# A change to a kernel

A Trainium2 kernel in raw Bass. Each change is traced through the code before it is run; then its result is given, and at the end why.

## The inputs

The reference program's inputs, by name, type and shape:

~~~text
L0_attn_x: float32 [32, 256, 128]
L0_attn_Wq: float32 [128, 128]
L0_attn_bq: float32 [128]
L0_attn_Wk: float32 [128, 128]
L0_attn_bk: float32 [128]
L0_attn_Wv: float32 [128, 128]
L0_attn_bv: float32 [128]
L0_attn_Wo: float32 [128, 128]
L0_attn_bo: float32 [128]
L0_attn_prior_lambda: float32 []
L0_ffn_gate_w: float32 [12, 128]
L0_ffn_expert_bias: float32 [12]
L0_ffn_w1: float32 [8, 256, 128]
L0_ffn_w2: float32 [8, 128, 256]
~~~

## The kernel

This version passes the check below. Parts that the changes do not touch are left out, as marked.

~~~python
from contextlib import ExitStack
import concourse.bass as bass
from concourse import mybir
F32 = mybir.dt.float32
F32R = mybir.dt.float32r
BF16 = mybir.dt.bfloat16
I32 = mybir.dt.int32
ALU = mybir.AluOpType
ACT = mybir.ActivationFunctionType
AX = mybir.AxisListType
P = 128
def wait(eng, sem, value):
    if not (isinstance(value, int) and value <= 0):
        eng.wait_ge(sem, value)
def alone(eng, waits_met):
    eng.sem_inc(waits_met, 1)
def bc(ap, axis, n):
    ap = ap.unsqueeze(axis)
    shape = list(ap.shape)
    shape[axis] = n
    return ap.broadcast_to(shape)
def build(nc, x, wq, bq, wk, bk, wv, bv, wo, bo, lam, gate, ebias, w1, w2, ident, tri, prior, out, reach):
    N, D = x.shape
    E = gate.shape[1]
    FE = w1.shape[1] // 256
    L = prior.shape[0]
    H, HD = 16, 8
    TILES = N // P
    NBATCH = N // L
    G, J = 4, 4
    KT = L // P
    QSCALE = float(HD) ** -0.5
# ... lines 33 to 123 left out
    assert D == P and FE * 256 == w1.shape[1] and KT == 2 and G * J == H and E == 12 and FE == 8
    ROOM = {q: (CAP[q], NTH[q] % 2) for q in ROUTED}
    xg_all = {(n, i): nc.dram_tensor(f"xg{n}_{i}", (n * GS, 2 * D), BF16).ap() for n, i in sorted(set(ROOM.values()))}
    yg_all = {(n, i): nc.dram_tensor(f"yg{n}_{i}", (n * GS + 16, D), F32).ap() for n, i in sorted(set(ROOM.values()))}
    kq_kept = nc.dram_tensor("kq_kept", (P, 4, L), BF16).ap()
    PARTS = {room: {ROOM[3]: 2, ROOM[4]: 5}.get(room, 1) for room in ROOM.values()}
    xg = {q: xg_all[ROOM[q]] for q in ROUTED}
    yg = {q: yg_all[ROOM[q]] for q in ROUTED}
    with ExitStack() as ctx:
        def sb(name, shape, dt=F32):
            return ctx.enter_context(nc.sbuf_tensor(name, shape, dt))
        def sem(name):
            return ctx.enter_context(nc.semaphore(name))
        x_all = sb("x_all", [P, TILES * D])
        big = sb("big", [P, 2 * YB * D])
        w1_f = big[:, 0:FE * 256].rearrange("p (e f) -> p e f", f=256)
        y_back = big[:].rearrange("p (t c d) -> p t c d", c=2, d=D)
# ... lines 141 to 149 left out
        zeros = sb("zeros", [P, 2 * D], BF16)
# ... lines 151 to 157 left out
        xn = sb("xn", [P, XB, D])
        xs = sb("xs", [P, 2, TS, 2 * D], BF16)
# ... lines 160 to 201 left out
        y_rows = sb("y_rows", [P, RY, 2, D])
        wstage = sb("wstage", [P, 4, P])
        wq_s = sb("wq_s", [P, P])
        wq_hi = sb("wq_hi", [P, P], BF16)
        wq_lo = sb("wq_lo", [P, P], BF16)
        wk_hi = sb("wk_hi", [P, P], BF16)
        wk_lo = sb("wk_lo", [P, P], BF16)
        wv_hi = sb("wv_hi", [P, P], BF16)
# ... lines 210 to 216 stand in the diff
        thirds_f = sb("thirds_f", [96, 32])
        thirds = sb("thirds", [96, 32], BF16)
        a_stats = sb("a_stats", [P, KT, 6])
        a_meanvar = sb("a_meanvar", [P, KT, 2])
        a_var_eps = sb("a_var_eps", [P, KT])
        a_rstd = sb("a_rstd", [P, KT])
        a_xn = sb("a_xn", [P, KT, D])
        a_xt_hi = sb("a_xt_hi", [P, L], BF16)
# ... lines 225 to 230 left out
        v_op = sb("v_op", [P, 2, KT, H // 2, 3, 16])
        row_max = sb("row_max", [P, 2, 2, KT, J])
        max_cols = sb("max_cols", [P, 2, 2, KT, J, 32], BF16)
        ot_sb = sb("ot_sb", [P, 2, L])
        rden = sb("rden", [P, KT, H])
        o_n = sb("o_n", [P, KT, D])
        o_t = sb("o_t", [P, L])
        bias_parts = sb("bias_parts", [P, 3, D], BF16)
        three_rows = sb("three_rows", [P, P], BF16)
        banks = ctx.enter_context(nc.psum_tensor("banks", [P, 8, 512], F32))
        x_in = [sem(f"x_in{s}") for s in range(HALF)]
        consts_in, w1_in, w2_in, gate_in, attn_in = (
            sem("consts_in"), sem("w1_in"), sem("w2_in"), sem("gate_in"), sem("attn_in"))
        zero_in = {k: sem(f"zero_in{k[0]}_{k[1]}") for k in xg_all}
        out_stored = sem("out_stored")
        pool_set, dve_set, pool_split, ffn_ready, tri_ready, attn_ready, attn_pool_ready = (
            sem("pool_set"), sem("dve_set"), sem("pool_split"), sem("ffn_ready"), sem("tri_ready"), sem("attn_ready"),
# ... lines 248 to 253 stand in the diff
            "step gap_ready tanh_ready weights_ready chosen_ready ranked_done ranks_read "
            "owners_ready slots_ready zero_ready zero_added low_ready mix_ready").split()}
        C = {n: sem(f"c_{n}") for n in (
            "up_done h_ready down_done y_ready").split()}
        scattered = [sem(f"scattered{i}") for i in range(2)]
        cols_in = [sem(f"cols_in{i}") for i in range(RX // 2)]
        y_out = [sem(f"y_out{i}") for i in range(RY // 2)]
        gathered = [sem(f"gathered{t}") for t in range(YB)]
        kq_in = [sem(f"kq_in{i}") for i in range(2)]
        kq_out = sem("kq_out")
        combined, dense_added = sem("combined"), sem("dense_added")
        A = {n: sem(f"a_{n}") for n in (
            "stats_done var_ready rstd_ready rstd_step norm_step xn_ready xn_turned xt_hi_ready xt_ready "
            "kq_done kq_hi_ready kq_ready v_done v_ready "
# ... lines 268 to 273 left out
        def tile_cols(t, n=1):
            return x_all[:, bass.ds(t * D, n * D)]
        block = ctx.enter_context(nc.Block())
        @block.sync
        def _(sp):
            x_tiles = x.rearrange("(n p) d -> p n d", p=P)
            xv = x_all[:].rearrange("p (n d) -> p n d", d=D)
            def load_x(q):
                t0, nt = SEG[q]
                sp.dma_start(xv[:, t0:t0 + nt, :], x_tiles[:, t0:t0 + nt, :]).then_inc(x_in[q], 16)
            def clear(n, i, part=0):
                rows = xg_all[n, i].rearrange("(n p) c -> p n c", p=P)
                k = 2 * n // PARTS[n, i]
                sp.dma_start(rows[:, part * k:part * k + k, :], bc(zeros[:], 1, k)).then_inc(zero_in[n, i], 16)
                if part:
                    return
                sp.dma_start(yg_all[n, i][n * GS:n * GS + 16, :], zeros[0:16, :].bitcast(F32)).then_inc(zero_in[n, i], 16)
            load_x(0)
            sp.dma_start(ident_f[:], ident).then_inc(consts_in, 16)
            sp.dma_start(tri_f[:], tri).then_inc(consts_in, 16)
            sp.dma_start(gate_t[:], gate).then_inc(gate_in, 16)
            sp.dma_start(ebias_b[:], ebias.broadcast_to([P, E])).then_inc(gate_in, 16)
            load_x(1)
            sp.dma_start(big[:, 0:FE * 256], w1).then_inc(w1_in, 16)
            sp.dma_start(w_all[:].bitcast(F32).rearrange("p (e f) -> p e f", e=FE)[:, :, 256:512],
                         w2.rearrange("p (e f) -> p e f", e=FE)).then_inc(w2_in, 16)
            for n, w in enumerate((wq, wk, wv, wo)):
# ... lines 301 to 307 stand in the diff
                sp.dma_start(band[32 * r:32 * r + 32, :],
                             prior[L // 2 - 32:L // 2, L // 2 - 32 - reach:L // 2 + reach]).then_inc(attn_in, 16)
            load_x(2)
            sp.wait_ge(pool_set, 1)
            clear(*ROOM[0])
            clear(*ROOM[2])
            def load_cols(q, g):
                pair = (EB[q] + g) // 2
                both = min(2, groups[q] - g)
                if g == 0:
                    sp.wait_ge(scattered[NTH[q] % 2], landed(q))
                if pair >= RX // 2:
                    sp.wait_ge(C["up_done"], LAST[pair - RX // 2])
                sp.dma_start_transpose(x_cols[:, pair % (RX // 2), :, 0:both * GS],
                                       xg[q][g * GS:(g + both) * GS, :]).then_inc(cols_in[pair % (RX // 2)], 16)
            def store_y(q, g):
                m = EB[q] + g
                both = min(2, groups[q] - g)
                if g == 0:
                    used = [i for i in ROUTED if i < q and ROOM[i] == ROOM[q]]
                    wait(sp, combined, TE[used[-1]] if used else 0)
                wait(sp, C["y_ready"], GB[q] + g + both)
                rows = yg[q][g * GS:(g + both) * GS, :]
                sp.dma_start(rows.rearrange("(a p j) d -> p a (j d)", a=both, p=P),
                             y_rows[:, m % RY:m % RY + both].rearrange("p a j d -> p a (j d)")
                             ).then_inc(y_out[m // 2 % (RY // 2)], 16)
            def store_out(q):
                t0, nt = SEG[q]
                if q in DENSE:
                    sp.wait_ge(dense_added, DE[q])
                else:
                    sp.wait_ge(combined, TE[q])
                sp.dma_start(out_tiles[:, t0:t0 + nt, :], xv[:, t0:t0 + nt, :]).then_inc(out_stored, 16)
# ... lines 341 to 354 left out
            def keep_rows(b):
                sp.wait_ge(A["kq_hi_ready"], b + 1)
                sp.wait_ge(A["kq_ready"], b + 1)
                wait(sp, kq_in[(b - 1) % 2], 96 * ((b - 1) // 2 + 1))
                for part, rows in enumerate((kq_hi, kq_lo)):
                    sp.dma_start(kq_kept[:, 2 * part:2 * part + 2, :], rows[:]).then_inc(kq_out, 16)
            def operand_row(b, i):
                if i == 0:
                    sp.wait_ge(kq_out, 32 * (b + 1))
                    wait(sp, A["shift_ready"], 2 * (b - 1))
                if i == 3:
                    wait(sp, A["st_done"], 16 * (b - 1))
                dst, which, part = ((q_in, 0, (0, 1, 0)), (k_op, 1, (0, 0, 1)))[i // 3]
                sp.dma_start(
# ... lines 369 to 374 left out
            for b in range(-1, NBATCH - 2):
# ... lines 376 to 388 left out
            experts(5, RX, NBATCH - 1)
# ... lines 390 to 396 left out
            sp.wait_ge(out_stored, 16 * (NSEG - HALF))
        U, Y, GR, GD, TF = (0, 1), (2, 3), 4, 5, 7
        ST, MX, PV, M = (0, 1), (2, 3, 4), 5, (6, 7)
        RB, RK = 6, 0
        @block.tensor
        def _(pe):
            def turn_tokens(q, k):
# ... lines 404 to 407 left out
                for t in range(t1 - t0):
                    mm = pe.transpose(banks[:, TF, bass.ts(t, P)], xn[:, (OFF[q] + t0 + t) % XB, :], ident_f[:])
                mm.then_inc(R["xn_turned"], 1)
            def gate_logits(q, k):
# ... lines 412 to 415 left out
                if q == 7:
                    pe.wait_ge(A["ot_ready"], NBATCH)
                t0, t1 = chunk(q, k)
                for t in range(t1 - t0):
                    mm = pe.matmul(banks[:, GD if q in DENSE else GR, bass.ts(t0 + t, E)], xt_f[:, m % 2, bass.ts(t, P)], gate_t[:],
                                   start=True, stop=True)
                mm.then_inc(R["gate_done"], 1)
            def count_ranks(q):
# ... lines 424 to 427 left out
                pe.matmul(banks[:, RB, RK:RK + nt * E], tri_h[:], chosen[:, 0:nt * E], start=True, stop=False,
                          skip_group_check=True)
                for k in range(1, nt + 1):
                    mm = pe.matmul(banks[:, RB, RK + k * E:RK + (nt + 1) * E], ones_h[:],
# ... lines 432 to 454 left out
            def up(q, g, e):
# ... lines 456 to 459 left out
                hi, lo = (x_cols[:, m // 2 % (RX // 2), part, bass.ts(m % 2, GS)] for part in range(2))
                first_layer(n, hi, lo, e)
            def first_layer(n, hi, lo, e):
                for c in range(2):
                    o = banks[:, U[n % 2], bass.ts(c, GS)]
                    w_hi = w_all[:, bass.ds(e + c * P, P)]
                    w_lo = w_all[:, bass.ds(e + 256 + c * P, P)]
# ... lines 467 to 470 left out
            def dense_up(q, g):
# ... lines 472 to 475 left out
                first_layer(n, xd_hi[:, bass.ts(g // FE, GS)], xd_lo[:, bass.ts(g // FE, GS)], g % FE * WE)
# ... lines 477 to 486 left out
            def down(q, g, e):
# ... lines 488 to 492 left out
                for c in range(2):
                    w = w_all[:, bass.ds(e + 512 + 2 * c * P, 2 * P)].bitcast(F32)
                    for j in range(2):
                        o = banks[:, Y[m // 2 % 2], bass.ts(2 * (m % 2) + j, P)]
                        mm = pe.matmul(o, h_f[:, n % 4, bass.ds(c * GS + j * P, P)], w, start=c == 0 and j == 0,
# ... lines 498 to 502 left out
            def experts(q, nxt=None, b=None, held=None):
# ... lines 504 to 507 left out
                for g in range(ng + 2):
# ... lines 509 to 514 left out
                    if 2 <= g < ng + 2:
                        down(q, g - 2, held.pop(g - 2))
                    for what, i in at.get(g, ()):
                        if what == "turn":
                            turn_tokens(nxt, i)
                        if what == "gate":
                            gate_logits(nxt, i)
                        if what == "ranks":
                            count_ranks(nxt)
# ... lines 524 to 529 stand in the diff
                        project(0)
                    if q == 0 and g == 8:
                        pe.wait_ge(R["xtf_ready"], K0[3])
                        values(0)
                    if q == 0 and g == 15:
                        turn_tokens_of(1)
                    if q == 0 and g == 17:
                        project(1)
            def banks_left(b):
                pe.wait_ge(A["max_done"], 16 * b + 10 if b < NBATCH else 16 * b)
                wait(pe, A["ot_ready"], b - 1)
                wait(pe, A["shift_ready"], 2 * b + 1 if b < NBATCH else 2 * b)
# ... lines 542 to 550 left out
            def turn_tokens_of(b):
# ... lines 552 to 554 left out
                for t in range(KT):
                    mm = pe.transpose(banks[:, M[0], bass.ts(t, P)], a_xn[:, t, :], ident_f[:])
                mm.then_inc(A["xn_turned"], 1)
            def project(b):
                wait(pe, A["xt_ready"], b + 1)
                for which, w_hi, w_lo in ((0, wq_hi, wq_lo), (1, wk_hi, wk_lo)):
                    o = banks[:, M[0], bass.ts(which, L)]
                    pe.matmul(o, w_hi[:], a_xt_hi[:], start=True, stop=False)
                    pe.matmul(o, w_hi[:], a_xt_lo[:], start=False, stop=False)
                    pe.matmul(o.rearrange("p (t c) -> p t c", t=KT), bias_parts[:, which, :], bc(three_rows[:], 1, KT),
                              start=False, stop=False)
                    mm = pe.matmul(o, w_lo[:], a_xt_hi[:], start=False, stop=True)
                mm.then_inc(A["kq_done"], 1)
            def values(b):
# ... lines 569 to 575 stand in the diff
                mm.then_inc(A["v_done"], 1)
            def raw_half(rb, par, v, k):
                gp, qt, j = raw_tile(v)
                r, g = 32 * j, 2 * gp + k
                return pe.matmul(banks[:, MX[(16 * rb + v) % 3], bass.ts(k, L)],
                                 q_in[r:r + 32, par, g, bass.ts(qt, P)], k_op[r:r + 32, par, g, :],
                                 start=k == 0, stop=True, skip_group_check=True)
            def score_half(b, par, u, k):
                gp, kt, j = u // 8, u % 8 // 4, u % 4
                r, g = 32 * j, 2 * gp + k
                return pe.matmul(banks[:, ST[u % 2], bass.ts(k, L)], k_op[r:r + 32, par, g, bass.ts(kt, P)],
# ... lines 587 to 602 left out
            def add_band(bank, tile, r):
# ... lines 604 to 606 left out
                return pe.matmul(banks[32 * r:32 * r + 32, bank, :].rearrange("p (k c) -> p k c", k=2)[:, :, c0:c1],
                                 thirds[:], bc(band_parts[:, first:first + c1 - c0], 1, 2),
# ... lines 609 to 619 left out
            def weighted(b, par, w):
                gp, kt, k = w // 4, w % 4 // 2, w % 2
                wait(pe, A["exp_done"], 16 * b + 4 * (w // 2) + 4)
                if w == 0:
                    wait(pe, A["v_ready"], b + 1)
                    wait(pe, A["ot_ready"], b)
                for j in range(J):
                    v = v_op[:, par, kt, J * k + j].rearrange("p s c -> p (s c)")[:, bass.ds(16 * gp, 32)]
                    mm = pe.matmul(banks[32 * j:32 * j + 32, PV, bass.ts(k, L)], v,
                                   probs[:, w // 2 % 2, j, bass.ts(k, L)],
                                   start=w == 0, stop=gp == 1 and kt == 1, skip_group_check=True)
                mm.then_inc(A["pv_done"], 1)
            def turn_cols(b, par, gp):
                wait(pe, A["cols_ready"], 2 * b + gp + 1)
                o = banks[:, M[1], :].bitcast(BF16)
                for k in range(2):
                    for qt in range(KT):
                        mm = pe.transpose(o[:, bass.ts(2 * k + qt, P)],
                                          max_cols[:, gp, k, qt].rearrange("p j c -> p (j c)"), ident_h[:])
                mm.then_inc(A["cols_turned"], 1)
            def turn(b, par, ahead=True, main=True, behind=True, then=None, held=None):
                nxt = 1 - par
                for s in range(8):
                    rb, rpar, v = (b, par, 2 * s + 10) if s < 3 else (b + 1, nxt, 2 * s - 6)
                    raws = main if s < 3 else ahead
# ... lines 645 to 647 left out
                    if raws:
                        prior_to_raws(rb, v)
                    if s == 7 and then:
                        pe.wait_ge(A["exp_done"], 16 * b + 15 + GB[then] % 2)
                        up(then, 0, held[0])
                    if s == 0:
                        if behind:
                            weighted(b - 1, nxt, 6)
# ... lines 656 to 672 stand in the diff
                    if s == 4:
                        if main:
# ... lines 675 to 680 stand in the diff
                                for k in range(2):
                                    mm = pe.transpose(banks[:, M[1], bass.ts(2 * qt + k, P)],
                                                      ot_sb[:, k, bass.ts(qt, P)], ident_f[:])
                            mm.then_inc(A["ot_turned"], 1)
                    if s == 5:
                        if main:
                            weighted(b, par, 3)
                        if behind:
                            wait(pe, A["o_ready"], b)
                            for t in range(KT):
                                mm = pe.transpose(banks[:, M[1], bass.ts(t, P)], o_n[:, t, :], ident_f[:])
                            mm.then_inc(A["on_turned"], 1)
                    if s == 6:
                        if main:
                            weighted(b, par, 4)
                        if behind:
                            wait(pe, A["o_ready2"], b)
                            wait(pe, A["kq_ready"], min(b + 3, NBATCH))
                            wait(pe, A["x_added"], b - 1)
                            for t in range(KT):
                                o = banks[:, M[0], bass.ts(t, P)]
                                pe.matmul(o, three_rows[:], bias_parts[:, 2, :], start=True, stop=False)
                                mm = pe.matmul(o, o_t[:, bass.ts(t, P)], wstage[:, 3, :], start=False, stop=True)
                            mm.then_inc(A["proj_done"], 1)
                    if s == 7:
                        if ahead:
                            wait(pe, A["o_ready2"], b)
                            wait(pe, A["v_ready"], b + 2)
# ... lines 709 to 724 left out
            for b in range(1, NBATCH):
# ... lines 726 to 731 left out
                turn(b, b % 2, ahead=b < NBATCH - 1, then=then, held=held)
            turn(NBATCH, 0, ahead=False, main=False)
# ... lines 734 to 736 left out
        def _(act):
            def token_cols(q, k):
# ... lines 739 to 745 left out
                turned = banks[:, TF, 0:(t1 - t0) * P]
                if q not in DENSE:
                    act.activation(xt_f[:, m % 2, 0:(t1 - t0) * P], turned, ACT.Copy).then_inc(R["xtf_ready"], 1)
# ... lines 749 to 751 left out
                act.activation(xt_f[:, m % 2, 0:(t1 - t0) * P], turned, ACT.Copy)
                act.activation(xd_hi[:, t0 * P:t1 * P], turned, ACT.Copy).then_inc(R["xtf_ready"], 1)
# ... lines 754 to 765 left out
            def add_zero_expert(q, t):
                wait(act, R["zero_ready"], q + 1)
# ... lines 768 to 772 left out
            def silu(q, g):
# ... lines 774 to 776 left out
                u, f = banks[:, U[n % 2], :], h_f[:, n % 4, :]
# ... lines 778 to 791 left out
            def take_y(q, g):
# ... lines 793 to 800 left out
                act.activation(y_rows[:, first % RY:first % RY + both].rearrange("p a j d -> p (a j d)"),
                               banks[:, Y[m // 2 % 2], 0:both * GS], ACT.Copy).then_inc(C["y_ready"], both)
            def experts(q, nxt=None, zero=()):
                ng = groups[q]
                at = plan(nxt)
                for g in range(ng + 2):
# ... lines 807 to 811 left out
                    if 2 <= g < ng + 2:
                        take_y(q, g - 2)
                    for what, i in at.get(g, ()):
                        if what == "turn":
                            token_cols(nxt, i)
                        if what == "weigh":
                            weigh(nxt)
                    if q == 0 and g == 4:
                        token_cols_of(0)
# ... lines 821 to 826 stand in the diff
                        high_part(1)
            wv4 = w_all[:].rearrange("p (e c) -> p e c", c=WE)
            def high_weights():
                act.wait_ge(w1_in, 16)
                act.activation(wv4[:, :, 0:256], w1_f, ACT.Copy).then_inc(high_ready, 1)
            route(0)
            def token_cols_of(b):
# ... lines 834 to 839 stand in the diff
                act.activation(kq_hi[:].rearrange("p w c -> p (w c)"), banks[:, M[0], :],
                               ACT.Copy).then_inc(A["kq_hi_ready"], 1)
            def turn(b, par, ahead=True, main=True, behind=True, zero=None):
                for s in range(8):
                    if s == 2 and behind:
                        wait(act, A["pv_done"], 8 * b)
                        wait(act, A["ot_turned"], b - 1)
                        act.activation(ot_sb[:].rearrange("p k c -> p (k c)"),
                                       banks[:, PV, :], ACT.Copy).then_inc(A["ot_ready"], 1)
                    for u in (2 * s, 2 * s + 1):
                        if main:
                            four = u // 4
                            wait(act, A["st_done"], 16 * b + u + 1)
                            wait(act, A["pv_done"], 8 * b + 2 * four - 2)
                            act.activation(probs[:, four % 2, u % 4, :], banks[:, ST[u % 2], :],
                                           ACT.Exp).then_inc(A["exp_done"], 1)
                    if zero:
# ... lines 857 to 862 stand in the diff
                        high_part(b + 2)
                    if s == 5 and behind:
                        wait(act, A["on_turned"], b)
                        wait(act, A["proj_done"], b - 1)
                        act.activation(o_t[:], banks[:, M[1], 0:L], ACT.Copy).then_inc(A["o_ready2"], 1)
            dense_experts(1, [(0, t) for t in range(tiles[0])])
            route(2)
            experts(0)
            turn(-1, 1, main=False, behind=False, zero=ZERO[-1])
            turn(0, 0, behind=False)
            for b in range(1, NBATCH):
                if b in PHASES:
                    experts(*PHASES[b])
                turn(b, b % 2, ahead=b < NBATCH - 1, zero=ZERO.get(b))
            turn(NBATCH, 0, ahead=False, main=False)
# ... lines 878 to 880 left out
        def _(pool):
# ... lines 882 to 894 left out
            pool.memset(v_op[:], 0.0).then_inc(pool_set, 1)
            pool.wait_ge(pool_set, 3)
            pool.memset(v_op[:, :, :, :, 0:3:2, HD:HD + 1], 1.0)
            def token_root(q, h):
                pool.wait_ge(R["aggr_done"], H0[q] + h + 1)
                half = slice(OFF[q] + 8 * h, OFF[q] + min(8 * h + 8, SEG[q][1]))
                pool.tensor_scalar(var_eps[:, half], meanvar[:, half, 1], EPS, 1.0, ALU.add,
# ... lines 902 to 911 left out
            def scatter_rows(q, t0, t1, paced=None):
# ... lines 913 to 918 left out
                for t in range(t0, t1):
                    for c in range(2):
                        pace(paced, c)
                        pool.indirect_dma_start(
                            xg[q], bass.IndirectOffsetOnAxis(slots[:, q % 4, c, t:t + 1], 0),
                            xs[:, NTH[q] % 2, t, :], None, bounds_check=CAP[q] * GS - 1,
                            oob_is_err=False).then_inc(scattered[NTH[q] % 2], 16)
            def gather_rows(q, t0, t1, paced=None):
# ... lines 927 to 930 left out
                for t in range(t0, t1):
                    for c in range(2):
                        pace(paced, c)
                        i = (TB[q] + t) % YB
                        pool.indirect_dma_start(
                            y_back[:, i, c, :], None, yg[q],
                            bass.IndirectOffsetOnAxis(slots[:, q % 4, c, t:t + 1], 0)).then_inc(gathered[i], 16)
            def attention_constants():
# ... lines 939 to 946 left out
                pool.wait_ge(attn_in, 192)
                done(pool.tensor_scalar(wq_s[:], wstage[:, 0, :], QSCALE, 1.0, ALU.mult, ALU.mult))
                split(wq_hi[:], wq_lo[:], wq_s[:])
                split(wk_hi[:], wk_lo[:], wstage[:, 1, :])
                split(wv_hi[:], wv_lo[:], wstage[:, 2, :]).then_inc(attn_pool_ready, 1)
            def root(S, b, n, ve, rs, mv):
                wait(pool, S["var_ready"], b + 1)
                alone(pool, waits_met)
                pool.tensor_scalar(ve[:], mv[:, :, 1], EPS, 1.0, ALU.add, ALU.mult).then_inc(S["rstd_step"], 1)
# ... lines 956 to 958 left out
            def norm_apply(S, b, tile0, n, mv, rs, dst):
                wait(pool, S["var_ready"], b + 1)
                wait(pool, S["xn_turned"], b)
                pool.tensor_tensor(dst[:], tile_cols(tile0, n).rearrange("p (t d) -> p t d", d=D),
                                   bc(mv[:, :, 0], 2, D), ALU.subtract).then_inc(S["norm_step"], 1)
                wait(pool, S["norm_step"], b + 1)
                wait(pool, S["rstd_ready"], b + 1)
                pool.tensor_tensor(dst[:], dst[:], bc(rs[:], 2, D), ALU.mult).then_inc(S["xn_ready"], 1)
            def batch_norm(b):
                if b >= KT + 1:
                    pool.wait_ge(A["cols_ready"], 2 * (b - 2) + 1)
                root(A, b, KT, a_var_eps, a_rstd, a_meanvar)
                norm_apply(A, b, KT * b, KT, a_meanvar, a_rstd, a_xn)
            def spread(rows, q, t0, t1, b, steps, first=0):
                n = 2 * (t1 - t0)
                normed = b + (first > 5)
                for t in range(t0, t1):
                    at = [first + (2 * (t - t0) + c) * steps // n for c in range(2)]
                    if normed * 8 + 6 <= b * 8 + at[0] and normed + 3 < NBATCH:
# ... lines 978 to 982 left out
                if normed * 8 + 6 <= b * 8 + first + steps and normed + 3 < NBATCH:
# ... lines 984 to 1055 left out
        def _(dve):
# ... lines 1057 to 1078 left out
            def token_stats(q, k):
# ... lines 1080 to 1082 left out
                if k == 0 and q >= HALF:
                    dve.wait_ge(A["x_added"], (t0 + SEG[q][1]) // KT)
# ... lines 1085 to 1101 left out
            def token_split(q, k):
# ... lines 1103 to 1107 left out
                dve.tensor_copy(xs[:, NTH[q] % 2, four, 0:D], xn[:, r0:r0 + t1 - t0, :]).then_inc(R["hi_done"], 1)
                dve.wait_ge(R["hi_done"], KB[q] + k + 1)
                dve.tensor_tensor(xs[:, NTH[q] % 2, four, D:2 * D], xn[:, r0:r0 + t1 - t0, :], xs[:, NTH[q] % 2, four, 0:D],
# ... lines 1111 to 1114 left out
            def best_expert(q):
                nt = SEG[q][1]
                dve.wait_ge(R["gate_done"], K0[q + 1])
                link(dve.tensor_tensor(logits[:, 0:nt], banks[:, GD if q in DENSE else GR, 0:nt * E].rearrange("p (t e) -> p t e", e=E),
                                       bc(ebias_b[:], 1, nt), ALU.add))
                link(dve.tensor_reduce(top0[:, 0:nt], logits[:, 0:nt], AX.X, ALU.max))
                link(dve.tensor_tensor(eq[:, 0:nt], logits[:, 0:nt], bc(top0[:, 0:nt], 2, E), ALU.is_equal))
            def best_once(q):
                nt = SEG[q][1]
                link(dve.tensor_tensor(ranked[:, 0:nt], eq[:, 0:nt], bc(rank[:], 1, nt), ALU.mult))
                link(dve.tensor_reduce(first0[:, 0:nt], ranked[:, 0:nt], AX.X, ALU.max))
                link(dve.tensor_tensor(hot0[:, 0:nt], bc(rank[:], 1, nt), bc(first0[:, 0:nt], 2, E), ALU.is_equal))
# ... lines 1127 to 1129 left out
            def next_expert(q):
                nt = SEG[q][1]
                link(dve.scalar_tensor_tensor(masked[:, 0:nt], hot0[:, 0:nt], LOWEST, logits[:, 0:nt], ALU.mult, ALU.add))
# ... lines 1133 to 1135 left out
            def next_once(q):
                nt = SEG[q][1]
                link(dve.tensor_tensor(eq[:, 0:nt], masked[:, 0:nt], bc(top1[:, 0:nt], 2, E), ALU.is_equal))
                link(dve.tensor_tensor(ranked[:, 0:nt], eq[:, 0:nt], bc(rank[:], 1, nt), ALU.mult))
                link(dve.tensor_reduce(first1[:, 0:nt], ranked[:, 0:nt], AX.X, ALU.max))
                link(dve.tensor_tensor(hot1[:, 0:nt], bc(rank[:], 1, nt), bc(first1[:, 0:nt], 2, E), ALU.is_equal))
# ... lines 1142 to 1144 left out
                dve.tensor_tensor(chosen[:, 0:nt * E].rearrange("p (t e) -> p t e", e=E), hot0[:, 0:nt], hot1[:, 0:nt],
                                  ALU.add).then_inc(R["chosen_ready"], 1)
# ... lines 1147 to 1149 left out
            def weights(q):
                nt = SEG[q][1]
                dve.wait_ge(R["tanh_ready"], q + 1)
                dve.tensor_scalar(wts[:, q % 4, 0, 0:nt], tanh_gap[:, 0:nt], 0.25, 0.25, ALU.mult, ALU.add)
                dve.tensor_scalar(wts[:, q % 4, 1, 0:nt], tanh_gap[:, 0:nt], -0.25, 0.25, ALU.mult,
                                  ALU.add).then_inc(R["weights_ready"], 1)
# ... lines 1156 to 1159 left out
                link(dve.tensor_tensor(w_zero[:, 0:nt], z0[:, 0:nt], z1[:, 0:nt], ALU.add))
                wait(dve, R["zero_added"], ZE[q - 2] if q >= 2 else 0)
                link(dve.tensor_tensor(z_gain[:, 0:nt], w_zero[:, 0:nt], rstd[:, OFF[q]:OFF[q] + nt], ALU.mult))
                dve.tensor_scalar(z_scale[:, q % 2, 0:nt], z_gain[:, 0:nt], 1.0, None, ALU.add)
                dve.scalar_tensor_tensor(z_bias[:, q % 2, 0:nt], z_gain[:, 0:nt], -1.0, meanvar[:, OFF[q]:OFF[q] + nt, 0], ALU.mult,
                                         ALU.mult).then_inc(R["zero_ready"], 1)
            def expert_bases(q):
                nt = SEG[q][1]
                dve.wait_ge(R["ranked_done"], NTH[q] + 1)
                counts = banks[:, RB, RK + nt * E:RK + nt * E + FE]
                link(dve.tensor_scalar(n_shift[:], counts, 1.0 / GS, (GS - 1.0) / GS - 0.5 + 0.5 / GS,
                                       ALU.mult, ALU.add))
                link(dve.tensor_scalar(n_round[:], n_shift[:], MAGIC, None, ALU.add))
                link(dve.tensor_scalar(scan0[:, 4:], n_round[:], -MAGIC, float(GS), ALU.add, ALU.mult))
                link(dve.tensor_tensor(scan1[:, 4:], scan0[:, 4:], scan0[:, 3:3 + FE], ALU.add))
                link(dve.tensor_tensor(scan2[:, 4:], scan1[:, 4:], scan1[:, 2:2 + FE], ALU.add))
                link(dve.tensor_tensor(ends[:], scan2[:, 4:], scan2[:, 0:FE], ALU.add))
                dve.tensor_tensor(past[:], bc(first_slot[0:1, :], 2, FE), bc(ends[0:1, :], 1, NG), ALU.is_ge)
                link(dve.tensor_tensor(base[:, 0:FE], ends[:], scan0[:, 4:], ALU.subtract))
            def slot_owners(q):
                link(dve.tensor_reduce(owner_f[:], past[:], AX.X, ALU.add))
# ... lines 1181 to 1183 left out
                dve.tensor_tensor(slot_e[:, 0:nt], banks[:, RB, RK:RK + nt * E].rearrange("p (t e) -> p t e", e=E),
                                  bc(base[:], 1, nt), ALU.add).then_inc(R["ranks_read"], 1)
            def slot_picks(q):
# ... lines 1187 to 1190 left out
                dve.tensor_reduce(slot0[:, 0:nt], pick0[:, 0:nt], AX.X, ALU.add)
                link(dve.tensor_reduce(slot1[:, 0:nt], pick1[:, 0:nt], AX.X, ALU.add))
# ... lines 1193 to 1226 left out
            def mixture(q):
                nt = tiles[q]
                dve.tensor_tensor(pick0[:, 0:nt], hot0[:, 0:nt], bc(wts[:, q % 4, 0, 0:nt], 2, E), ALU.mult)
                link(dve.tensor_tensor(pick1[:, 0:nt], hot1[:, 0:nt], bc(wts[:, q % 4, 1, 0:nt], 2, E), ALU.mult))
                dve.tensor_tensor(mix[:, 0:nt], pick0[:, 0:nt], pick1[:, 0:nt], ALU.add).then_inc(R["mix_ready"], 1)
                dve.wait_ge(R["mix_ready"], DENSE.index(q) + 1)
            def dense_sums(q, g):
# ... lines 1234 to 1238 left out
                for i in range(2):
                    for j in range(2):
                        t = g // FE * 2 + j
                        xt = tile_cols(SEG[q][0] + t)
                        y = dve.scalar_tensor_tensor(xt, banks[:, Y[m // 2 % 2], bass.ts(2 * i + j, P)],
                                                     mix[:, t, (g + i) % FE:(g + i) % FE + 1], xt, ALU.mult, ALU.add)
# ... lines 1245 to 1259 left out
            def combine(q, t):
# ... lines 1261 to 1264 left out
                link(dve.scalar_tensor_tensor(xt, y_back[:, n % YB, 0, :], wts[:, q % 4, 0, t:t + 1], xt,
                                              ALU.mult, ALU.add))
                dve.scalar_tensor_tensor(xt, y_back[:, n % YB, 1, :], wts[:, q % 4, 1, t:t + 1], xt,
                                         ALU.mult, ALU.add).then_inc(combined, 1)
            def experts(q, nxt=None):
# ... lines 1270 to 1273 left out
                for g in range(max(ng, *at, 0) + 1):
                    for what, i in at.get(g, ()):
# ... lines 1276 to 1294 left out
                            weights(nxt)
                        if what == "bases":
                            expert_bases(nxt)
                        if what == "slots" and not fine:
                            token_slots(nxt)
                        if what == "slots" and fine:
                            (slot_owners, slot_picks)[i](nxt)
                        if what == "low":
                            dense_low(nxt, i)
# ... lines 1304 to 1310 stand in the diff
                        token_low(0)
# ... lines 1312 to 1321 stand in the diff
                        low_part_of(1)
                    if q == 6 and g in between:
                        combine(5, between.index(g))
                    if q == 6 and g < 2:
                        combine(4, 24 + 2 * g)
                        combine(4, 25 + 2 * g)
                    if q == 5 and 3 <= g < 27 and g % 2 == 1:
                        combine(4, (g - 3) // 2)
            n = [0]
            def done(ins):
                n[0] += 1
                ins.then_inc(dve_set, 1)
                dve.wait_ge(dve_set, n[0])
            def key_constants():
                iv = ident_f[:].rearrange("p (j c) -> p j c", c=32)
                done(dve.tensor_reduce(k_rows[:, 0:1], iv[:, :, 3:8:4], AX.XY, ALU.add))
                dve.tensor_copy(k_op[:].rearrange("p b g c -> p (b g c)"),
                                k_rows[:, 0:1].broadcast_to([P, 2 * G * L]))
            def bias_constants():
# ... lines 1341 to 1346 stand in the diff
                    dve.memset(three_rows[r:r + 1, :], 1.0)
                done(dve.tensor_tensor(bias_rows[:], bias_rows[:], bias_parts[:], ALU.subtract))
                dve.tensor_copy(bias_parts[32:33], bias_rows[32:33])
                done(dve.tensor_copy(bias_parts[64:65], bias_rows[64:65]))
                dve.tensor_tensor(bias_parts[64:65], bias_rows[64:65], bias_parts[64:65],
                                  ALU.subtract).then_inc(bias_ready, 1)
            def band_constants():
                done(dve.tensor_scalar(band[:], band[:], lam_b[0:96, 0:1], None, ALU.mult))
                done(dve.tensor_copy(band_parts[:], band[:]))
# ... lines 1356 to 1365 left out
            def batch_stats(b):
                norm_stats(A, b, KT * b, KT, a_stats, a_meanvar)
            def batch_moments(b):
                norm_moments(A, b, KT, a_stats, a_meanvar)
            def maxima(b, v):
# ... lines 1371 to 1374 left out
                dve.tensor_reduce(row_max[:, gp, :, qt, j], banks[:, MX[(16 * b + v) % 3], :].rearrange("p (k c) -> p k c", k=2),
# ... lines 1376 to 1381 left out
                hi, lo = mc[:, :, :, 3], mc[:, :, :, 7]
                dve.tensor_scalar(hi, rm, -1.0, None, ALU.mult).then_inc(A["max_step"], 1)
                wait(dve, A["max_step"], 2 * b + gp + 1)
                dve.scalar_tensor_tensor(lo, rm, -1.0, hi, ALU.mult, ALU.subtract).then_inc(A["cols_ready"], 1)
            def merge(b, par, gp):
                wait(dve, A["cols_turned"], 2 * b + gp + 1)
                dve.wait_ge(kq_in[par], 96 * (b // 2 + 1))
                wait(dve, A["st_done"], 16 * b - 8 + 8 * gp)
                two = slice(2 * gp, 2 * gp + 2)
# ... lines 1391 to 1402 stand in the diff
            def low_part_of(b):
                wait(dve, A["kq_hi_ready"], b + 1)
                dve.tensor_tensor(kq_lo[:].rearrange("p w c -> p (w c)"), banks[:, M[0], :],
                                  kq_hi[:].rearrange("p w c -> p (w c)"), ALU.subtract).then_inc(A["kq_ready"], 1)
            def turn(b, par, ahead=True, main=True, behind=True):
                nxt = 1 - par
                for s in range(8):
                    rb, v = (b, 2 * s + 10) if s < 3 else (b + 1, 2 * s - 6)
                    raws = main if s < 3 else ahead
                    if raws:
                        maxima(rb, v)
                    if s == 4 and 0 <= b < NBATCH - 2:
                        low_part_of(b + 2)
                    if s == 6 and 3 <= b + 3 < NBATCH:
                        batch_moments(b + 3)
                    if s == 3 and main:
                        merge(b, par, 1)
                    if s == 7 and ahead:
                        merge(b + 1, nxt, 0)
                    if raws:
                        maxima(rb, v + 1)
                    if s == 2 and main:
# ... lines 1425 to 1432 stand in the diff
                        ov = banks[:, M[1], :].rearrange("p (q h c) -> p q h c", q=KT, c=16)
                        dve.reciprocal(rden[:], ov[:, :, :, HD]).then_inc(A["rden_step"], 1)
                        wait(dve, A["rden_step"], b)
                        dve.tensor_tensor(o_n[:].rearrange("p q (h d) -> p q h d", d=HD), ov[:, :, :, 0:HD],
                                          bc(rden[:], 3, HD), ALU.mult).then_inc(A["o_ready"], 1)
                    if s == 5 and 3 <= b + 3 < NBATCH:
                        batch_stats(b + 3)
                    if s == 0 and b == 0:
# ... lines 1441 to 1444 left out
                    if s == 6 and ahead:
                        columns(b + 1, 0)
                    if s == 7 and behind:
                        wait(dve, A["proj_done"], b)
                        wait(dve, A["x_added"], b - 1)
                        xt = tile_cols(KT * (b - 1), KT)
                        dve.tensor_tensor(xt, banks[:, M[0], 0:KT * D], xt,
                                          ALU.add).then_inc(A["x_added"], 1)
# ... lines 1453 to 1479 left out
            for b in range(1, NBATCH):
                if b in PHASES:
                    experts(*PHASES[b])
                turn(b, b % 2, ahead=b < NBATCH - 1)
            turn(NBATCH, 0, ahead=False, main=False)
# ... lines 1485 to 1488 left out
def kernel(**inputs):
# ... lines 1490 to 1492 left out
    def f32(name):
        return np.asarray(inputs[name])
    x = f32("L0_attn_x")
    B, L, D = x.shape
    w1, w2 = f32("L0_ffn_w1"), f32("L0_ffn_w2")
    FE, F, _ = w1.shape
    def in_pairs(w, axis):
        rest = w.shape[1 - axis]
        heads = (2, 8, 8) + (rest,) if axis == 0 else (rest,) + (2, 8, 8)
        return np.swapaxes(w.reshape(heads), axis, axis + 1).reshape(w.shape)
    pos = np.arange(L, dtype=np.float32)
    dist = np.abs(pos[:, None] - pos[None, :])
    prior = np.zeros_like(dist)
    for period, weight, sigma in ((1.0, 0.8, 0.5), (30.0, 0.4, 2.0)):
        prior = prior + np.float32(weight) * np.exp(-(dist - np.float32(period)) ** 2 / np.float32(2.0 * sigma ** 2))
    arrays = {
# ... lines 1509 to 1515 stand in the diff
        "ebias": f32("L0_ffn_expert_bias").reshape(1, -1),
        "w1": w1.transpose(2, 0, 1).reshape(D, FE * F),
        "w2": w2.transpose(0, 2, 1).reshape(FE * F // 128, 128, D).transpose(1, 0, 2).reshape(128, -1),
        "ident": np.eye(128, dtype=np.float32),
        "tri": np.triu(np.ones((128, 128), dtype=np.float32), 1),
        "prior": prior.astype(np.float32),
    }
    arrays = {k: np.ascontiguousarray(v) for k, v in arrays.items()}
# ... lines 1524 to 1526 left out
    out = nc.dram_tensor("out", (B * L, D), F32, kind="ExternalOutput").ap()
# ... lines 1528 to 1530 left out
    return r.results[0]["out"].reshape(B, L, D)
~~~

## The check

Each version is built for the chip and then run in the instruction-level simulator with its race detector on. The run must end, and the outputs must be finite and agree with the reference within bounds. A version can fail by a data race, a semaphore race, a deadlock, NaN or inf, wrong values, a read of memory that it has not written, or a refusal by the build. The simulator fills memory that was never written with NaN and refuses most reads of bytes that still belong to an earlier tile.

## Change 1, to the kernel above

~~~diff
--- before.py
+++ after.py
@@ -210,7 +210,8 @@
         wv_lo = sb("wv_lo", [P, P], BF16)
         bias_rows = sb("bias_rows", [P, 3, D])
         k_rows = sb("k_rows", [P, 2])
-        bv_b = sb("bv_b", [P, D])
+        bv_col = sb("bv_col", [P, 1])
+        bv_cols = sb("bv_cols", [P, P])
         lam_b = sb("lam_b", [P, 1])
         band = sb("band", [96, WIDE])
         band_parts = sb("band_parts", [96, WIDE], BF16)
@@ -248,6 +249,7 @@
             sem("attn_pool_ready"))
         high_ready = sem("high_ready")
         bias_ready = sem("bias_ready")
+        bv_ready, bv_through = sem("bv_ready"), sem("bv_through")
         waits_met = sem("waits_met")
         R = {n: sem(f"r_{n}") for n in (
             "stats_done aggr_done eps_added rstd_done xn_ready xn_turned xtf_ready gate_done hi_done split_done "
@@ -301,7 +303,7 @@
                 sp.dma_start(wstage[:, n, :], w).then_inc(attn_in, 16)
             sp.dma_start(bias_rows[:, 0, :], bq.broadcast_to([P, D])).then_inc(attn_in, 16)
             sp.dma_start(bias_rows[:, 1, :], bk.broadcast_to([P, D])).then_inc(attn_in, 16)
-            sp.dma_start(bv_b[:], bv.broadcast_to([P, D])).then_inc(attn_in, 16)
+            sp.dma_start(bv_col[:], bv).then_inc(attn_in, 16)
             sp.dma_start(bias_rows[:, 2, :], bo.broadcast_to([P, D])).then_inc(attn_in, 16)
             sp.dma_start(lam_b[:], lam.broadcast_to([P, 1])).then_inc(attn_in, 16)
             for r in range(3):
@@ -524,6 +526,10 @@
                     if q == 0 and g == 4:
                         pe.wait_ge(R["ranks_read"], NTH[2] + 1)
                         turn_tokens_of(0)
+                        pe.wait_ge(bv_ready, 1)
+                        pe.wait_ge(R["zero_ready"], 2)
+                        pe.matmul(banks[:, PV, 0:P], bv_cols[:], wstage[:, 3, :], start=True,
+                                  stop=True).then_inc(bv_through, 1)
                     if q == 0 and g == 6:
                         pe.wait_ge(attn_pool_ready, 1)
                         pe.wait_ge(bias_ready, 1)
@@ -569,7 +575,7 @@
                 wait(pe, A["xt_ready"], b + 1)
                 wait(pe, A["shift_ready"], 2 * b - 1)
                 for t in range(KT):
-                    o = banks[:, M[1], bass.ts(t, P)]
+                    o = banks[:, M[1], bass.ts(KT + t, P)]
                     pe.matmul(o, a_xt_hi[:, bass.ts(t, P)], wv_hi[:], start=True, stop=False)
                     pe.matmul(o, a_xt_hi[:, bass.ts(t, P)], wv_lo[:], start=False, stop=False)
                     mm = pe.matmul(o, a_xt_lo[:, bass.ts(t, P)], wv_hi[:], start=False, stop=True)
@@ -656,17 +662,16 @@
                     if s == 1:
                         if behind:
                             weighted(b - 1, nxt, 7)
-                        if ahead and b >= 0:
-                            values(b + 1)
                     if s == 2:
                         if main:
                             weighted(b, par, 0)
+                        if ahead and b >= 0:
+                            values(b + 1)
                         if 0 <= b < NBATCH - 2:
                             turn_tokens_of(b + 2)
                     if s == 3:
                         if main:
                             weighted(b, par, 1)
-                            wait(pe, A["v_ready"], min(b + 2, NBATCH))
                             turn_cols(b, par, 1)
                         if 0 <= b < NBATCH - 2:
                             project(b + 2)
@@ -675,6 +680,7 @@
                             weighted(b, par, 2)
                         if behind:
                             wait(pe, A["ot_ready"], b)
+                            wait(pe, A["v_ready"], min(b + 2, NBATCH))
                             wait(pe, A["o_ready2"], b - 1)
                             wait(pe, A["shift_ready"], 2 * b + 2 if main else 2 * b)
                             for qt in range(KT):
@@ -821,6 +827,8 @@
                     if q == 0 and g == 6:
                         act.wait_ge(attn_ready, 1)
                         high_part(0)
+                    if q == 0 and g == 9:
+                        take_values(0)
                     if q == 0 and g == 15:
                         token_cols_of(1)
                     if q == 0 and g == 17:
@@ -834,6 +842,11 @@
                 wait(act, A["xn_turned"], b + 1)
                 wait(act, A["v_done"], b)
                 act.activation(a_xt_hi[:], banks[:, M[0], 0:L], ACT.Copy).then_inc(A["xt_hi_ready"], 1)
+            def take_values(b):
+                wait(act, A["v_done"], b + 1)
+                act.activation(v_op[:, b % 2, :, :, 0:3:2, 0:HD],
+                               banks[:, M[1], KT * D:2 * KT * D].rearrange("p (t h s d) -> p t h s d", t=KT, s=2, d=HD),
+                               ACT.Copy).then_inc(A["v_ready"], 1)
             def high_part(b):
                 wait(act, A["kq_done"], b + 1)
                 wait(act, kq_out, 32 * b)
@@ -857,6 +870,8 @@
                         q, t0, t1 = zero
                         for t in range(t0 + s * (t1 - t0) // 8, t0 + (s + 1) * (t1 - t0) // 8):
                             add_zero_expert(q, t)
+                    if s == 2 and ahead and b >= 0:
+                        take_values(b + 1)
                     if s == 2 and 0 <= b < NBATCH - 2:
                         token_cols_of(b + 2)
                     if s == 3 and 0 <= b < NBATCH - 2:
@@ -1304,7 +1319,7 @@
                         if what == "mix":
                             mixture(nxt)
                     if q == 0 and g == 1:
-                        bias_constants()
+                        dve.tensor_copy(bv_cols[:], bv_col[:].broadcast_to([P, P])).then_inc(bv_ready, 1)
                     if q == 0 and g == 2:
                         band_constants()
                     if q == 0 and g == 5:
@@ -1312,10 +1327,9 @@
                     if q == 0 and g == 7:
                         low_part_of(0)
                     if q == 0 and g == 4:
+                        bias_constants()
                         batch_stats(1)
                         batch_moments(1)
-                    if q == 0 and g == 9:
-                        take_values(0)
                     if q == 0 and g == 16:
                         token_low(1)
                     if q == 0 and g == 18:
@@ -1341,6 +1355,8 @@
                 done(dve.tensor_reduce(thirds_f[:], ident_f[0:96, :].rearrange("p (j c) -> p c j", c=32), AX.X, ALU.add))
                 dve.tensor_copy(thirds[:], thirds_f[:])
                 dve.memset(three_rows[:], 0.0)
+                dve.wait_ge(bv_through, 1)
+                dve.tensor_tensor(bias_rows[:, 2, :], banks[:, PV, 0:P], bias_rows[:, 2, :], ALU.add)
                 done(dve.tensor_scalar(bias_rows[:, 0, :], bias_rows[:, 0, :], QSCALE, None, ALU.mult))
                 done(dve.tensor_copy(bias_parts[:], bias_rows[:]))
                 for r in range(0, 96, 32):
@@ -1391,12 +1407,6 @@
                 dve.tensor_tensor(q_op[:, two, :].rearrange("p g c -> p (g c)"),
                                   banks[:, M[1], :].bitcast(BF16)[:, 0:2 * L],
                                   q_in[:, par, two, :].rearrange("p g c -> p (g c)"), ALU.add).then_inc(A["shift_ready"], 1)
-            def take_values(b):
-                wait(dve, A["v_done"], b + 1)
-                dve.tensor_tensor(v_op[:, b % 2, :, :, 0:3:2, 0:HD],
-                                  banks[:, M[1], 0:KT * D].rearrange("p (t h s d) -> p t h s d", t=KT, s=2, d=HD),
-                                  bc(bv_b[:].rearrange("p (h s d) -> p h s d", s=2, d=HD), 1, KT),
-                                  ALU.add).then_inc(A["v_ready"], 1)
             def token_low(b):
                 wait(dve, A["xt_hi_ready"], b + 1)
                 dve.tensor_tensor(a_xt_lo[:], banks[:, M[0], 0:L], a_xt_hi[:], ALU.subtract).then_inc(A["xt_ready"], 1)
@@ -1425,8 +1435,6 @@
                         columns(b, 1)
                     if s == 2 and 0 <= b < NBATCH - 2:
                         token_low(b + 2)
-                    if s == 1 and ahead and b >= 0:
-                        take_values(b + 1)
                     if s == 4 and behind:
                         wait(dve, A["ot_turned"], b)
                         wait(dve, A["on_turned"], b - 1)
@@ -1509,7 +1517,7 @@
         "x": x.reshape(B * L, D),
         "wq": f32("L0_attn_Wq").T, "bq": f32("L0_attn_bq").reshape(1, D),
         "wk": f32("L0_attn_Wk").T, "bk": f32("L0_attn_bk").reshape(1, D),
-        "wv": in_pairs(f32("L0_attn_Wv").T, 1), "bv": in_pairs(f32("L0_attn_bv").reshape(1, D), 1),
+        "wv": in_pairs(f32("L0_attn_Wv").T, 1), "bv": in_pairs(f32("L0_attn_bv").reshape(D, 1), 0),
         "wo": in_pairs(f32("L0_attn_Wo").T, 0), "bo": f32("L0_attn_bo").reshape(1, D),
         "lam": f32("L0_attn_prior_lambda").reshape(1, 1),
         "gate": f32("L0_ffn_gate_w").T,
~~~

### Trace

1. Hunks in order.
- `bv_b` [P, D] is replaced by `bv_col` [P, 1] and `bv_cols` [P, P].
- New semaphores `bv_ready`, `bv_through`.
- SP loads `bv` into `bv_col`, still one +16 on `attn_in`.
- PE, q=0, g=4: a new matmul `bv_cols`ᵀ·`wstage[:, 3, :]` into bank PV (5), columns 0:128.
- `values` writes bank M[1] (7) at columns 256:512 instead of 0:256.
- PE `turn`: `values(b+1)` moves from s=1 to s=2; the `v_ready` wait before `turn_cols(b, par, 1)` is removed.
- PE s=4 gains that `v_ready` wait, inside `if behind`.
- ACT gains `take_values(0)` at q=0, g=9.
- ACT defines `take_values`: a Copy of bank 7, columns 256:512, into `v_op`.
- ACT `turn` calls `take_values(b+1)` at s=2.
- DVE g=1 fills `bv_cols`; `bias_constants` moves from g=1 to g=4.
- DVE loses `take_values(0)` at g=9.
- `bias_constants` adds bank 5 into `bias_rows[:, 2, :]`.
- DVE `take_values` and its call at s=1 are removed.
- Host: `bv` becomes (D, 1), permuted on axis 0.

2. Values. Normalised attention weights sum to 1, so bv can be carried through Wo into the output bias. The matmul gives out[m, n] = Σₖ bv[k]·wo[k, n] on every partition m. Both `bv` and `wo` use `in_pairs(..., 0)`, so row k matches; for (128, 1), `rest` = 1 and the reshape is (2, 8, 8, 1). `attn_in` still counts 4 + 5 + 3 = 12 DMAs = 192, the constant in `pool.wait_ge(attn_in, 192)`. The algebra holds.

3. Operands. The new matmul has two fp32 SBUF operands and a 128-column output inside one bank. The new DVE add has one PSUM input. The ACT Copy reads fp32 PSUM as (t, h, s, d) = (2, 8, 2, 8) and writes fp32 `v_op[:, b % 2, :, :, 0:3:2, 0:HD]`, also (2, 8, 2, 8). The t step (384) equals 8 × the h step (48), so the output collapses to three free dimensions. Nothing printed makes these illegal.

4. First reads. `bv_col` is written by DMA on `attn_in`; the DVE copy at g=1 must be ordered after that load. No DVE wait on `attn_in` is printed, so this is undecided. PE waits `bv_ready` 1, DVE waits `bv_through` 1 at g=4, and PE waits `bias_ready` at g=6. The new waits of PE's g=4 matmul need only DVE g=1 and earlier route work, so no cycle is visible. Whether `zero_ready` 2 frees bank 5 (also GD) from `best_expert(1)` depends on left-out lines; the printed `link` chain places the logits read before the weights.

5. DVE neighbours in `bias_constants`. The new add writes `bias_rows[:, 2, :]` with no semaphore. The next instruction touches only `bias_rows[:, 0, :]` and is wrapped in `done`. The full read `tensor_copy(bias_parts[:], bias_rows[:])` comes after that wait. The Trainium skill, "VectorE: DVE Perf Modes", states that a semaphore or one intervening DVE op removes the stale read; both stand here.

6. Bank 7, `turn(-1)`. `values(0)` runs at PE g=8 and ACT reads it at g=9, so `v_ready` = 1. At s=7, `wait(pe, A["v_ready"], b + 2)` = 1 precedes the left-out lines that hold the `turn_cols` for gp=0. That ACT read is ordered before the PE write.

7. Bank 7, `turn(0, 0, behind=False)`, PE side.
- s=2: `weighted(0, 0, 0)`, then `values(1)`. It waits `xt_ready` ≥ 2 and `shift_ready` ≥ 1, which is DVE's `merge(0, 0, 0)`. It writes columns 256:512 and sets `v_done` = 2. Then `turn_tokens_of(2)` on bank 6.
- s=3: `weighted(0, 0, 1)` waits `exp_done` ≥ 4; then `turn_cols(0, 0, 1)` waits `cols_ready` ≥ 2 and writes `banks[:, M[1], :].bitcast(BF16)` elements 0:512, bytes 0 to 1023, on all 128 partitions.
ACT's `take_values(1)` reads bytes 1024 to 2047 of the same bank, on all 128 partitions.

8. Is `take_values(1)` ordered before `turn_cols(0, 0, 1)`? In ACT's s=2 the exps u=4 and u=5 come first (`exp_done` 5, 6), then `take_values(1)`, then `token_cols_of(2)`. PE's waits ahead of the transposes:
- `exp_done` ≥ 4 is met by ACT's s=1, before `take_values(1)`.
- `cols_ready` ≥ 2 comes from DVE `columns(0, 1)` at s=2, which depends on the maxima and not on ACT's Copy.
- `project(2)` waits `xt_ready` ≥ 3. That needs `token_low(2)`, hence `xt_hi_ready` 3 from `token_cols_of(2)`, which follows `take_values(1)` on ACT. But `project(2)` is issued after `turn_cols`, so it orders nothing here.
- The score matmuls at the head of s=3 (u=6, 7) reuse banks 0 and 1 last read by exps u=4 and 5. Their waits are left out; the latest value those banks call for is `exp_done` 6, which is raised before `take_values(1)`.
- The old `wait(pe, A["v_ready"], min(b + 2, NBATCH))` = 2 would have ordered them. It is removed.
No printed line orders the ACT read against the PE write.

9. Do disjoint columns help? The Trainium skill, "PSUM — Partial Sum Buffer", states that two engines on one bank × quadrant collide whether they touch the same bytes or disjoint columns, and that guards must go by bank. A PE write and an ACT read of bank 7 in all four quadrants are unordered: a bank conflict.

10. DVE against ACT on bank 7. DVE s=3 `merge(0, 0, 1)` waits `cols_turned` ≥ 2 and reads bank 7, bytes 0 to 1023. Earlier on DVE, `token_low(2)` at s=2 waited `xt_hi_ready` ≥ 3, which places it after ACT's `take_values(1)`. That holds while b < NBATCH−2. At b = NBATCH−2 `token_low` is skipped but `take_values(NBATCH−1)` still runs. `merge` then waits `st_done` ≥ 16b and `cols_turned`, neither of which follows the ACT Copy, so a reader against reader conflict is also open there.

11. Middle trip, b=3. `values(4)` waits `shift_ready` ≥ 7 = `merge(3, ·, 0)`, the last DVE read of bank 7. ACT's `o_t` read at the previous s=5 is covered by `o_ready2` at s=6. At s=4 the transposes over the whole bank wait `v_ready` ≥ 5, which closes that pair. At s=3 `turn_cols(3, 1, 1)` waits `exp_done` ≥ 52 and `cols_ready` ≥ 8, while `take_values(4)` follows `exp_done` 54. The gap of step 8 recurs on every trip through b = NBATCH−2.

12. `v_op` reuse. `take_values(b+1)` overwrites slot (b+1) % 2, last read by `weighted(b-1, nxt, 7)` at s=1. `values(b+1)` follows it on PE, where matmuls complete in program order according to the Trainium skill, "TensorE: Matmul & The Clock Gate", and ACT waits `v_done` ≥ b+2. With `behind`, ACT also waits `pv_done` ≥ 8b. `a_xt_hi` is overwritten only after `wait(act, A["v_done"], b)`. Both close.

13. Deadlock. ACT at s=2 waits `v_done`, which needs `shift_ready` from the previous turn and `weighted(b, par, 0)`, met by `exp_done` 16b+4 and `ot_ready` b, both raised earlier on ACT. No cycle appears.

14. Weighing. Algebra, counts, shapes and slot reuse hold. The first fault is the unordered pair on bank 7 in `turn(0)`: the PE transposes of `turn_cols(0, 0, 1)` against ACT's `take_values(1)`. The missing order is structural and repeats each batch; the DVE/ACT pair of step 10 comes later. A pass would need a left-out wait at the head of PE's s=3 that follows the ACT Copy, or a detector that judges by bytes. The forecast is a PSUM bank conflict reported as a data race.

Verdict before the run: it fails with a data race (chance of passing: 24 in 100).

### Result

The version failed with a data race.

~~~text
PsumBankConflict: PSUM bank conflict (core 0): PE WRITE(banks) and the earlier Activation READ(banks) both use PSUM bank 7, partitions 0-31, and nothing orders them: the earlier instruction is Activation instruction #112 and engine PE is only synchronized with Activation instructions through #111.
Prior Instruction I-21497 : ACT Activation wait:S[a_v_done]>=2 out=[dt.float32@v_op_set+768:[[1536, 128], [48, 16], [32, 2], [1, 8]]] in=[dt.float32@banks_set+3840:[[4096, 128], [1, 256]], 0, 1, 0] func=ActivationFunctionType.Copy  update:S[a_v_ready]++1
Current Instruction I-2516 :  PE Matmult wait:S[a_cols_ready]>=2 out=[dt.bfloat16@banks_set+7168:[[8192, 128], [1, 128]]] in=[dt.bfloat16@ident_h_set:[[128, 128], [1, 128]], dt.bfloat16@max_cols_set+512:[[1024, 128], [1, 128]]] start_tensor_calc=True stop_tensor_calc=True is_transpose=True tile_size=(128, 128) tile_position=(0, 0) 
~~~

## Trying a fix

Step 8 of the trace found this fault: ACT #112, waiting `a_v_done` >= 2, is `take_values(1)`; the PE transpose waiting `a_cols_ready` >= 2 is the first in `turn_cols(0, 0, 1)`. PE's knowledge stops at #111. Restoring the removed `v_ready` wait there supplies the missing order.

~~~diff
--- before.py
+++ after.py
@@ -673,4 +673,5 @@
                         if main:
                             weighted(b, par, 1)
+                            wait(pe, A["v_ready"], min(b + 2, NBATCH))
                             turn_cols(b, par, 1)
                         if 0 <= b < NBATCH - 2:
~~~

`v_ready` >= b + 2 follows `take_values(b + 1)`, so the transposes follow its bank 7 read, and `merge` follows through `cols_turned`. The last batch is capped at NBATCH. ACT needs `values(b + 1)`, which PE issues at s=2, ahead of the new wait, so no cycle is visible. The s=4 wait stays, harmlessly. What remains is a later fault that the early stop hid, in left-out waits or in the numbers of the bias; that risk looks modest. Chance of passing: 87 in 100.

The patched version passed the check.

The run confirms that the restored `v_ready` wait orders the pair in bank 7 and that nothing hidden behind it fails the check; the patched version was not run on a chip. It cures the fault and keeps the change. It gives up only the freedom of the gp=1 transposes to start before `take_values(b + 1)` has read the bank. The wait left at s=4 repeats one already met and adds no order.

## Why change 1 failed

The rule that decides the case goes by bank × quadrant: the Trainium skill, "PSUM — Partial Sum Buffer", states that two engines collide there even at disjoint columns, and the message applies the same rule. Before the change, the `v_ready` wait ahead of `turn_cols(b, par, 1)` ordered the read before the transposes, and so did the `cols_ready` wait inside it, since `take_values(b + 1)` stood on DVE ahead of `columns(b, 1)`. With the read on ACT the `cols_ready` wait no longer covers it, so the `v_ready` wait is needed. On a chip, an overlap in time would raise `PSUM_COLLISION` and could corrupt the values read (not run).

The trace in hindsight. Steps 7 to 9 decided it and hold; the message names their pair.

Step 8 left open the waits at the head of s=3; the message settles that none of them follows the Copy. Step 4 rested on left-out lines for `attn_in` and bank 5; the patched version keeps those lines and passes the check. Step 14's doubt about a detector that judges by bytes is settled: it judges by bank.

Step 10's second pair is closed in the patched version: `merge(b, par, 1)` waits `cols_turned`, which now follows the restored `v_ready` wait, at b = NBATCH−2 as well.

To carry over. When an access to a PSUM bank moves to other columns or to another engine, or a wait beside it is dropped or delayed, list every other engine's access to that bank and quadrant and find the semaphore that orders each pair; disjoint columns do not replace it.
